# A change to a kernel

A Trainium2 kernel in raw Bass. Each change is traced through the code before it is run; then its result is given, and at the end why.

## The inputs

From the reference program:

~~~python
kernel_name = 'mk_adaln_d2_jaxref_r8_0a7223'
~~~

The reference program's inputs, by name, type and shape:

~~~text
L0_attn_x: float32 [4, 512, 256]
L0_attn_Wq: float32 [256, 256]
L0_attn_Wkv: float32 [32, 256]
L0_attn_Wo: float32 [256, 256]
L0_ffn_router_weight: float32 [64, 256]
L0_ffn_router_bias: float32 [64]
L0_ffn_expert_bias: float32 [64, 256]
L0_c: float32 [4, 256]
L0_wmod: float32 [256, 1536]
L1_attn_Wq: float32 [2048, 256]
L1_attn_Wk: float32 [2048, 256]
L1_attn_Wv: float32 [2048, 256]
L1_attn_Wo: float32 [256, 2048]
L1_attn_gq: float32 [128]
L1_attn_gk: float32 [128]
L1_ffn_lut: float32 [16]
L1_ffn_gate_idx: int32 [688, 256]
L1_ffn_up_idx: int32 [688, 256]
L1_ffn_down_idx: int32 [256, 688]
L1_c: float32 [4, 256]
L1_wmod: float32 [256, 1536]
~~~

## The kernel

This version passes the check below. Parts that the changes do not touch are left out, as marked.

~~~python
from contextlib import ExitStack
import concourse.bass as bass
from concourse import mybir
F32 = mybir.dt.float32
F32R = mybir.dt.float32r
BF16 = mybir.dt.bfloat16
I32 = mybir.dt.int32
ALU = mybir.AluOpType
ACT = mybir.ActivationFunctionType
AX = mybir.AxisListType
P = 128
NB = 4
SEQ = 512
QT = SEQ // P
D = 256
KT = D // P
NH = 16
HD0 = 16
HD1 = 128
HG = 4
NG = NH // HG
ITEMS = HG * QT
ITEMS0 = NH * QT
NE = 64
TOPK = 8
INTER = 688
MT = -(-INTER // P)
LAST = INTER - (MT - 1) * P
LUT = 16
PIECE = INTER // 2
NMOD = 6
SA, CA, GA, SB, CB, GB = range(NMOD)
NEWTON = 3
# ... lines 34 to 36 left out
EPS = 1e-5
# ... lines 38 to 43 left out
GU = len(UNITS)
SLOTS0 = NG * GU
# ... lines 46 to 50 left out
S_BANKS = (0, 1, 4)
VALUE = TURN + 2
PRE = SLOTS0
PRE_LAG = -PRE - 1
# ... lines 55 to 60 stand in the diff
PT_TILES = PT_STEP * (QT - 1) + QT
SCORE_BANKS = (3, 4, 2)
class Chain:
    def __init__(self, eng, sem):
        self.eng, self.sem, self.base, self.n = eng, sem, 0, 0
    def begin(self, base):
        self.base, self.n = base, 0
# ... lines 68 to 70 left out
    def wait(self):
        self.eng.wait_ge(self.sem, self.base + self.n)
    def step(self, ins):
        self.mark(ins)
        self.wait()
def rsqrt_seed(dve, ch, y, t, v):
    ch.step(dve.tensor_scalar(t.bitcast(I32), v.bitcast(I32), 1, None, ALU.arith_shift_right))
    ch.mark(dve.tensor_scalar(y.bitcast(I32), t.bitcast(I32), -1.0, float(0x5F3759DF), ALU.mult, ALU.add))
def rsqrt_newton(dve, ch, y, t, v):
    ch.wait()
    ch.step(dve.tensor_tensor(t, y, y, ALU.mult))
    ch.step(dve.scalar_tensor_tensor(out=t, in0=t, scalar=-0.5, in1=v, op0=ALU.mult, op1=ALU.mult))
    ch.mark(dve.scalar_tensor_tensor(out=y, in0=t, scalar=1.5, in1=y, op0=ALU.add, op1=ALU.mult))
def at(s, lag, length):
    return [(s - lag - b * SLOTS0, b) for b in range(NB) if 0 <= s - lag - b * SLOTS0 < length]
def f32(ap):
    return ap.bitcast(F32)
def build(nc, a, out):
    x_v = a["x"].rearrange("b (t p) d -> p (b t) d", p=P)
    out_v = out.rearrange("b (t p) d -> p (b t) d", p=P)
# ... lines 91 to 96 stand in the diff
        def sem(name):
# ... lines 98 to 100 left out
        def sb(stack, name, shape, dt=F32):
            return stack.enter_context(nc.sbuf_tensor(name, shape, dt))
        bank = [top.enter_context(nc.psum_tensor(f"bank{i}", [P, 512], F32)) for i in range(8)]
# ... lines 104 to 111 left out
        hN = sb(top, "hN", [P, QT, D])
        hH = sb(top, "hH", [P, KT, SEQ], F32R)
        hL = sb(top, "hL", [P, KT, SEQ], F32R)
        hF = sb(top, "hF", [P, KT, SEQ])
# ... lines 116 to 127 stand in the diff
        qhi = sb(s0, "qhi", [P, 2, SEQ], BF16)
        qmi = sb(s0, "qmi", [P, 2, SEQ], BF16)
        qlo = sb(s0, "qlo", [P, 2, SEQ], BF16)
# ... lines 131 to 139 stand in the diff
        cT = sb(s0, "cT", [P, 2, KT, NB])
        sc = sb(s0, "sc", [P, 2, KT, VW])
        fH = sb(s0, "fH", [P, KT, SEQ], F32R)
# ... lines 143 to 152 stand in the diff
                              ((0, D), (D, P), (D + P, HD0), (D + P + HD0, D), (2 * D + P + HD0, NE)))
        ebias = sb(s0, "ebias", [NE, D])
        rbias = sb(s0, "rbias", [P, NE])
# ... lines 156 to 165 stand in the diff
        oH0 = sb(s0, "oH0", [P, KT, SEQ], F32R)
        oL0 = sb(s0, "oL0", [P, KT, SEQ], F32R)
        lg = sb(s0, "lg", [P, QT, NE])
        ex = sb(s0, "ex", [P, QT, NE + 1])
        rest = sb(s0, "rest", [P, QT, NE])
# ... lines 171 to 204 stand in the diff
        s1.close()
        s2 = ExitStack()
        sg = sb(s2, "sg", [P, 2, SEQ])
# ... lines 208 to 215 stand in the diff
        cols = bank[4][:, 0:2 * 4 * KT * NB].rearrange("p (c i k b) -> p c i k b", c=2, i=4, k=KT)
        def gate(tile, kind, b):
            return tile[:, kind, bass.ds(b, 1), :]
        def mm3(pe, o, wH, wL, mH, mL, start, stop):
            pe.matmul(o, wL, mH, start=start, stop=False)
            pe.matmul(o, wH, mL, start=False, stop=False)
            return pe.matmul(o, wH, mH, start=False, stop=stop)
        class Norm:
# ... lines 224 to 227 left out
            def dve_part(self, part, dve, ch, b, tiles=QT, at=0, carry=False):
# ... lines 229 to 249 left out
                else:
                    ch.wait()
                    dve.scalar_tensor_tensor(out=nb, in0=mv[:, 0:tiles, 0], scalar=-1.0, in1=y, op0=ALU.mult,
                                             op1=ALU.mult).then_inc(self.st, 1)
# ... lines 254 to 266 stand in the diff
                    for t in range(QT):
                        last = pe.transpose(bank[first + k][:, t * P:(t + 1) * P], self.xn[:, t, k * P:(k + 1) * P],
# ... lines 269 to 276 left out
            def act_high(self, act, b, high):
                for k in range(KT):
                    act.wait_ge(self.hm, b * KT + k + 1)
                    act.activation(high[:, k, :], self.hf[:, k, :], ACT.Copy).then_inc(self.hi, 1)
            def dve_low(self, dve, b, high, low):
                for k in range(KT):
                    dve.wait_ge(self.hi, b * KT + k + 1)
                    dve.tensor_tensor(low[:, k, :], self.hf[:, k, :], f32(high[:, k, :]), ALU.subtract).then_inc(self.lo, 1)
            def wait_turned(self, eng, b):
                eng.wait_ge(self.tp, (b + 1) * KT)
            def wait_read(self, eng, b):
# ... lines 288 to 295 stand in the diff
        norm_f1 = Norm("norm_f1", 3, hN, hF, sm)
# ... lines 297 to 300 left out
        silu_c, cols_pe, cols_ready, rows_pe, rows_ready, gates_saved, gates_loaded, ebg_ready = map(
# ... lines 302 to 305 left out
        qkv_pe, q_scaled, q_split, q_stored, k_low, k_read, v_read = map(
            sem, ("qkv_pe", "q_scaled", "q_split", "q_stored", "k_low", "k_read", "v_read"))
        dchain = [sem(f"dve_chain{i}") for i in range(6)]
        q_loaded = [sem(f"q_loaded{g}") for g in range(NG)]
        s0_pe, max0, nm_turned, nm_ready, st_pe, exp0, pv0, o_copied, o_turned, oev0 = map(
            sem, ("scores0", "max0", "negmax_turned", "negmax_ready", "scoresT0", "exp0",
                  "pv0", "o_copied", "o_turned", "o0_ready"))
        ot_pe, ot_hi, ot_lo, y0_pe = map(sem, ("oT_pe", "oT_hi", "oT_lo", "y0_pe"))
        r_pe, r_nmax, r_exp, r_w, r_tp, r_wT, r_y, r_read = map(
# ... lines 315 to 322 stand in the diff
        s1_pe, max1, exp1, nrm1, t1_pe, ev1, pv1, o1_hi, o1_lo, y1_pe, x1_add = map(
            sem, ("scores1", "max1", "exp1", "normed1", "turned1", "pT1_ready", "pv1", "o1_hi", "o1_lo",
# ... lines 325 to 331 left out
        def vector_carrier(dve):
            dve.memset(pad[:, carriers[0]:carriers[0] + 1], 0.0)
            carriers[0] += 1
# ... lines 335 to 362 left out
        def _(sp):
# ... lines 364 to 390 left out
            def load_negmax(b, g):
                sp.wait_ge(nm_turned, b * NG + g + 1)
# ... lines 393 to 398 stand in the diff
            for b in range(NB):
# ... lines 400 to 409 left out
                    load_q(b + 1, 0)
# ... lines 411 to 440 stand in the diff
                    sp.dma_start(out_v[:, bass.ds(b * QT + 2 * t2, 2), :], xb(b, 2 * t2, 2)).then_inc(stored, 16)
            sp.wait_ge(stored, NB * 2 * 16)
        @block.gpsimd
        def _(pool):
# ... lines 445 to 468 left out
            for tile, i, kind in ((gate0, 0, GA0), (gate0, 1, GC0), (gate1, 0, GA1), (gate1, 1, GB1)):
                pool.dma_start(tile[:, i, :, :].rearrange("p b d -> p (b d)"),
                               gates[kind].to_broadcast([P, NB * D])).then_inc(gates_loaded, 16)
            pool.wait_ge(gates_loaded, 6 * 16)
# ... lines 473 to 478 stand in the diff
                        pool.wait_ge(y0_gated, b * 2 + t2 + 1)
                        pool.tensor_tensor(xb(b, 2 * t2, 2), xb(b, 2 * t2, 2), yg0[:, t2, :, :], ALU.add).then_inc(x0_add, 1)
                elif n == 25:
                    norm_f0.wait_turned(pool, b)
                    for t2 in range(2):
                        rows = hN[:, 2 * t2:2 * t2 + 2, :]
# ... lines 485 to 501 left out
            jobs += [(a["idx_down"][m * P:min((m + 1) * P, INTER), :], min(P, INTER - m * P), D, 2 * KT * INTER + m * D)
                     for m in range(MT)]
# ... lines 504 to 509 stand in the diff
                if i:
# ... lines 511 to 518 left out
                pool.dma_start(wffn_saved[:, to:to + cols], gacc[:, 0:cols]).then_inc(gat_dma, 16)
# ... lines 520 to 526 stand in the diff
            strips += [(2 * KT * INTER + j * (MT * D // 2), wdH[:, j * MT // 2:(j + 1) * MT // 2, :],
                        wdL[:, j * MT // 2:(j + 1) * MT // 2, :]) for j in range(2)]
            for i, (frm, hi, lo) in enumerate(strips):
                cols = INTER if i < 2 * KT else MT * D // 2
                raw = wraw[:, 0:cols]
# ... lines 532 to 541 left out
        def _(act):
# ... lines 543 to 549 left out
            def pre0(n, b):
# ... lines 551 to 568 left out
                elif n == 12:
                    act.wait_ge(qkv_pe, b * (KT + 2) + KT + 1)
                    act.wait_ge(k_read, b)
                    act.activation(khi[:, :], bank[6][:, :], ACT.Copy).then_inc(k_hi, 1)
# ... lines 573 to 581 stand in the diff
            act.wait_ge(cols_pe, 1)
# ... lines 583 to 587 left out
            act.wait_ge(cols_pe, 2)
            copy_cols(1, 4)
            act.wait_ge(cols_ready, 4)
            def after0(n, b):
                last = b == NB - 1
                if n == 4:
                    act.wait_ge(y0_pe, b * 2)
# ... lines 595 to 604 stand in the diff
                    else:
                        act.wait_ge(rows_pe, 2)
                    norm_f0.act_mod(act, b)
# ... lines 608 to 618 stand in the diff
                        act.activation(ex[:, t, 0:NE], lg[:, t, :], ACT.Exp, bias=rsm[:, 0, t:t + 1],
                                       accum_out=rsm[:, 1, t:t + 1]).then_inc(r_exp, 1)
# ... lines 621 to 630 stand in the diff
                elif n == 59:
                    if not last:
                        act.wait_ge(h1_stored, b * 32)
                    norm_a1.act_high(act, b, hH2 if last else hH)
                elif n == 62:
                    norm_a1.wait_ready(act, b)
# ... lines 637 to 652 stand in the diff
                    w = SEQ - k * P
                    act.wait_ge(st_pe, b * SLOTS0 + i + 1)
# ... lines 655 to 665 left out
                for n, b in at(s, PRE_LAG, PRE):
                    if b:
# ... lines 668 to 685 stand in the diff
                    dst = (qT, kT)[u % 2][:, :, t * P:(t + 1) * P]
                    act.activation(dst, bank[u % 3][:, :].rearrange("p (h t) -> p h t", h=HG), ACT.Copy,
                                   scale=1.0 if u % 2 else gqk[:, 2:3]).then_inc(tr_act, 1)
                for s in range(ITEMS + LAG1 + 2):
                    i = s - LAG1
                    if 0 <= i < ITEMS:
                        h, t = i // QT, i % QT
                        act.wait_ge(t1_pe, it * ITEMS + i + 1)
                        act.wait_ge(pv1, it * HG + max(h - 1, 0))
                        tiles = pT1[:, h % 2, :].rearrange("p (a q) -> p a q", q=P)
                        act.activation(tiles[:, t:t + PT_STEP * t + 1:PT_STEP, :],
                                       bank[5 + i % 2][:, 0:(t + 1) * P].rearrange("p (k q) -> p k q", q=P),
                                       ACT.Copy).then_inc(ev1, 1)
                    if s < ITEMS:
                        i = s
                        n = (i % QT + 1) * P
                        act.wait_ge(max1, it * ITEMS + i + 1)
                        act.wait_ge(t1_pe, it * ITEMS + max(i - 3, 0))
                        act.activation(probs[:, i % 4, 0:n], bank[SCORE_BANKS[i % 3]][:, 0:n], ACT.Exp,
                                       bias=negmax[:, i:i + 1], accum_out=sums[:, i:i + 1]).then_inc(exp1, 1)
                    if norm and s == NORM_PARTS:
                        norm_f1.act_scale(act, 0, 1)
                    i = s - LAG1 - 2
                    if i >= 0 and i % QT == QT - 1:
                        h = i // QT
# ... lines 711 to 725 stand in the diff
                    act.wait_ge(f_h, b * MT + max(m - 1, 0))
# ... lines 727 to 743 left out
        def _(dve):
# ... lines 745 to 779 left out
            dve.scalar_tensor_tensor(out=gffn[VW:2 * VW, 0:D], in0=bank[3][VW:2 * VW, D:2 * D], scalar=1.0, in1=gb,
                                     op0=ALU.add, op1=ALU.mult).then_inc(rows_ready, 1)
            dve.tensor_tensor(gffn[VW:2 * VW, D:2 * D], bank[3][VW:2 * VW, 0:D], gb, ALU.mult).then_inc(rows_ready, 1)
            def after0(n, b):
                ch = ch_after
                last = b == NB - 1
                if n in (5, 6):
                    k = n - 5
                    dve.wait_ge(ot_hi, b * KT + k + 1)
                    dve.tensor_tensor(oL0[:, k, :], bank[6 + k][:, :], f32(oH0[:, k, :]), ALU.subtract).then_inc(ot_lo, 1)
# ... lines 790 to 809 left out
                elif n == 17:
# ... lines 811 to 817 stand in the diff
                                              rbias[:, :].rearrange("p (one e) -> p one e", one=1).to_broadcast([P, QT, NE]), ALU.add))
# ... lines 819 to 829 left out
                elif n == 35:
                    ch.mark(dve.reciprocal(rsm[:, 2, :], rsm[:, 1, :]))
                    ch.wait()
# ... lines 833 to 840 stand in the diff
# ... lines 841 to 855 left out
                elif n == 51:
                    norm_a1.dve_part(5, dve, ch, b)
# ... lines 858 to 873 stand in the diff
                    t = QT - 1 - j
                    w = (t + 1) * P
                    to = g * ITEMS + h * QT + t
# ... lines 877 to 903 left out
                for n, b in at(s, PRE_LAG, PRE):
                    if b:
# ... lines 906 to 912 stand in the diff
                    dve.tensor_tensor(ytmp[:, :, :], bank[5 + t2][:, :].rearrange("p (t d) -> p t d", d=D),
                                      gate(gate1, 0, b).to_broadcast([P, 2, D]), ALU.mult).then_inc(y1_gated, 1)
# ... lines 915 to 947 stand in the diff
                        n = (i % QT + 1) * P
                        dve.wait_ge(rsum1, it * ITEMS + i + 1)
# ... lines 950 to 961 left out
                    if i >= 0 and i % QT == QT - 1:
                        h = i // QT
                        dve.wait_ge(o1_hi, it * HG + h + 1)
                        dve.tensor_tensor(oL1[:, h, :], bank[7][:, :], f32(oH1[:, h, :]),
# ... lines 966 to 984 stand in the diff
# ... lines 985 to 1006 left out
        def _(pe):
# ... lines 1008 to 1066 left out
            def after0(n, b):
# ... lines 1068 to 1090 left out
                elif n in (28, 29):
# ... lines 1092 to 1102 stand in the diff
                elif n == 38:
# ... lines 1104 to 1120 left out
                elif n == 57:
# ... lines 1122 to 1127 stand in the diff
                    w = SEQ - k * P
# ... lines 1129 to 1174 left out
                for n, b in at(s, PRE_LAG, PRE):
                    if b:
# ... lines 1177 to 1182 stand in the diff
                    for h in range(HG):
                        if t == 0:
                            pe.wait_ge(o1_lo, it * HG + h + 1)
                        last = mm3(pe, bank[5 + t // 2][:, (t % 2) * D:(t % 2 + 1) * D], oH1[:, h, rows], oL1[:, h, rows],
# ... lines 1187 to 1210 stand in the diff
                    if u >= 3:
                        pe.wait_ge(tr_act, it * 2 * QT + u - 2)
                    for h in range(HG):
# ... lines 1214 to 1219 stand in the diff
# ... lines 1220 to 1238 left out
                    if 0 <= i and i % QT == QT - 1:
# ... lines 1240 to 1242 left out
                        for k in range(QT):
                            at = (PT_STEP * k + k) * P
# ... lines 1245 to 1258 stand in the diff
            def swiglu(b, following):
# ... lines 1260 to 1283 left out
RSQRT_STEPS = 2 + 3 * NEWTON
N1_STEPS = 5 + 1 + RSQRT_STEPS
# ... lines 1286 to 1292 left out
    for s, part in enumerate(K_SLOT):
        kmask[s * HD0:(s + 1) * HD0, part] = 1
    wk, wv = i["L0_attn_Wkv"][:HD0], i["L0_attn_Wkv"][HD0:]
    wqkv = np.stack([i[f"L1_attn_W{c}"].T for c in "qkv"]).reshape(3, KT, P, NG, HG * HD1)
# ... lines 1297 to 1325 left out
~~~

## The check

Each version is built for the chip and then run in the instruction-level simulator with its race detector on. The run must end, and the outputs must be finite and agree with the reference within bounds. A version can fail by a data race, a semaphore race, a deadlock, NaN or inf, wrong values, a read of memory that it has not written, or a refusal by the build. The simulator fills memory that was never written with NaN and refuses most reads of bytes that still belong to an earlier tile. The race detector takes semaphore waits and drains, with what follows from them, as order. Queue order serves between TensorE's matmuls and transposes, except in the row-tile case below; on another engine it does not order a compute instruction's write after an earlier compute instruction's read, whatever the distance. It also counts as data races, when nothing orders them, two engines on one PSUM bank and 32-partition quadrant, reads included; two matmuls from different row tiles of one tiling mode into one bank and quadrant; and two Pool instructions in which different Q7 cores both read or both write the same 16 partitions, the cores being counted from each operand's start partition. A wait on an engine's compute instruction covers its earlier compute instructions. Most reads of SBUF or PSUM bytes last written under another tensor's name are refused, padding included.

## Change 1, to the kernel above

~~~diff
--- before.py
+++ after.py
@@ -55,6 +55,14 @@
 AFTER = SLOTS0 + VALUE + 1
 CHAIN = 63
 Q_ORDER = (1, 0)
+EARLY_PE = {4: (0, 1), 10: (2, 3, 4, 5), 22: (6, 7, 8), 30: (9, 10, 11)}
+EARLY_ACT = {5: (0, 1), 12: (2, 3, 4, 5), 26: (6, 7, 8), 34: (9, 10, 11)}
+EARLY_DVE = {12: (0, 1), 19: (2, 3, 4, 5), 36: (6, 7)}
+EARLY_NORM = 53
+WCH = 384
+WQKV = 3 * KT * HG * HD1
+W_PARTS = tuple((o, WCH) for o in range(0, WQKV, WCH)) + tuple((WQKV + h * D, D) for h in range(HG))
+WALL = WQKV + HG * D
 VW = 32
 LAG1 = 3
 PT_STEP = QT - 1
@@ -91,6 +99,7 @@
     q_parts = nc.dram_tensor("q_parts", (3, D, NB * SEQ), BF16).ap()
     h1_saved = nc.dram_tensor("h1_saved", (NB, P, 2 * KT * SEQ), F32).ap()
     gates = nc.dram_tensor("gates", (6, 1, NB * D), F32).ap()
+    w1_saved = nc.dram_tensor("w1_saved", (NG, 2, P, WALL), F32).ap()
     wffn_saved = nc.dram_tensor("wffn_saved", (P, 2 * KT * INTER + MT * D), F32).ap()
     with ExitStack() as top:
         sems = {}
@@ -116,12 +125,14 @@
         gqk = sb(top, "gqk", [P, 3])
         stats = sb(top, "stats", [P, NB * QT, 6])
         mv = sb(top, "mv", [P, NB * QT, 2])
-        sm = sb(top, "sm", [P, 4, 2 * ITEMS])
+        sm = sb(top, "sm", [P, 4, QT])
+        sm1 = sb(top, "sm1", [P, 3, 2 * ITEMS])
         negmax = sb(top, "negmax", [P, ITEMS0])
         sums = sb(top, "sums", [P, ITEMS0])
         rsum = sb(top, "rsum", [P, ITEMS0])
         probs = sb(top, "probs", [P, 4, SEQ])
-        ytmp = sb(top, "ytmp", [P, 2, D])
+        ytmps = sb(top, "ytmps", [P, 2, 2, D])
+        ytmp = ytmps[:, 0, :, :]
         lut1 = sb(top, "lut1", [P, LUT])
         s0 = ExitStack()
         wmod = sb(s0, "wmod", [P, 2, KT, NMOD * D])
@@ -131,9 +142,14 @@
         khi = sb(s0, "khi", [P, SEQ], BF16)
         kmi = sb(s0, "kmi", [P, SEQ], BF16)
         qst = sb(s0, "qst", [P, NH * SEQ], BF16)
+        kst = sb(s0, "kst", [P, NB * SEQ], BF16)
+        klo = sb(s0, "klo", [P, SEQ])
+        q32 = sb(s0, "q32", [P, KT, SEQ])
+        vS = sb(s0, "vS", [P, NB * QT, VW])
+        pT0 = [probs] + [sb(s0, f"pT0_{j}", [P, HG, SEQ - j * P]) for j in range(1, QT)]
+        hA = sb(s0, "hA", [P, QT, D])
+        hFA = sb(s0, "hFA", [P, KT, SEQ])
         gate0 = sb(s0, "gate0", [P, 2, NB, D])
-        gsign = sb(s0, "gsign", [P, D])
-        gmag = sb(s0, "gmag", [P, D])
         grows = sb(s0, "grows", [P, D])
         gffn = sb(s0, "gffn", [2 * VW, 2 * D])
         ebg = sb(s0, "ebg", [NE + 1, NB, D])
@@ -143,10 +159,14 @@
         fL = sb(s0, "fL", [P, KT, SEQ], F32R)
         ones = sb(s0, "ones", [P, P])
         smA = sb(s0, "smA", [P, 4, NB * QT])
-        hA = sb(s0, "hA", [P, QT, D])
-        hFA = sb(s0, "hFA", [P, KT, SEQ])
         W0N = D + P + HD0 + D + NE
-        w0 = sb(s0, "w0", [P, KT, W0N])
+        s0w = ExitStack()
+        w0 = sb(s0w, "w0", [P, KT, W0N])
+        s0w.close()
+        sraw0 = sb(s0, "sraw0", [P, WCH])
+        shi0 = sb(s0, "shi0", [P, WCH], F32R)
+        slo0 = sb(s0, "slo0", [P, WCH], F32R)
+        sb(s0, "w0_rest", [P, KT * W0N - 3 * WCH])
         w0H = sb(s0, "w0H", [P, KT, W0N], F32R)
         w0L = sb(s0, "w0L", [P, KT, W0N], F32R)
         WQ, WK, WV, WO, WR = (slice(o, o + n) for o, n in
@@ -156,10 +176,6 @@
         kmask = sb(s0, "kmask", [P, 4])
         nmp = sb(s0, "nmp", [P, NMP, ITEMS], BF16)
         nmt = sb(s0, "nmt", [P, NMP * ITEMS], BF16)
-        q32 = sb(s0, "q32", [P, KT, SEQ])
-        klo = sb(s0, "klo", [P, SEQ])
-        kst = sb(s0, "kst", [P, NB * SEQ], BF16)
-        vS = sb(s0, "vS", [P, NB * QT, VW])
         rsum0_t = sb(s0, "rsum0_t", [P, QT, HG, 1])
         oRaw = sb(s0, "oRaw", [P, SEQ])
         oTok = sb(s0, "oTok", [P, QT, D])
@@ -171,34 +187,34 @@
         top8 = sb(s0, "top8", [P, QT, TOPK])
         rsm = sb(s0, "rsm", [P, 4, QT])
         wT = sb(s0, "wT", [NE + 1, SEQ])
-        pT0 = [probs] + [sb(s0, f"pT0_{j}", [P, HG, SEQ - j * P]) for j in range(1, QT)]
         wf = sb(s0, "wf", [P, KT * SEQ])
         wft = sb(s0, "wft", [P, KT * SEQ])
-        yg0 = wmod[:, 1, 0, 0:2 * 2 * D].rearrange("p (y t d) -> p y t d", y=2, d=D)
-        gb64 = wmod[0:NE, 1, 1, 0:NB * D].rearrange("p (b d) -> p b d", d=D)
+        yg0 = ytmps
+        gsign, gmag = (ytmps[:, 1, i, :] for i in range(2))
+        gb64 = hN[0:NE, :, :]
         hH2, hL2 = (w[:, 0:KT * SEQ].bitcast(F32R).rearrange("p (k t) -> p k t", k=KT) for w in (wf, wft))
         s0.close()
         s1 = ExitStack()
         wgH = sb(s1, "wgH", [P, 3 * KT, HG * HD1], F32R)
         wgL = sb(s1, "wgL", [P, 3 * KT, HG * HD1], F32R)
-        woH = sb(s1, "woH", [P, HG, D], F32R)
-        woL = sb(s1, "woL", [P, HG, D], F32R)
-        wo = sb(s1, "wo", [P, HG, D])
-        wg = sb(s1, "wg", [P, 3 * KT, HG * HD1])
         qk = sb(s1, "qk", [P, QT, 2, HG * HD1])
+        v1 = sb(s1, "v1", [P, QT, HG * HD1])
         qkst = sb(s1, "qkst", [P, QT * 2 * HG, 6])
         qT = sb(s1, "qT", [P, HG, SEQ])
         kT = sb(s1, "kT", [P, HG, SEQ])
-        v1 = sb(s1, "v1", [P, QT, HG * HD1])
+        woH = sb(s1, "woH", [P, HG, D], F32R)
+        woL = sb(s1, "woL", [P, HG, D], F32R)
         pT1 = sb(s1, "pT1", [P, 2, PT_TILES * P])
         oH1 = sb(s1, "oH1", [P, HG, SEQ], F32R)
         oL1 = sb(s1, "oL1", [P, HG, SEQ], F32R)
-        sg1 = ExitStack()
-        gidx = sb(sg1, "gidx", [P, PIECE], I32)
-        gacc = sb(sg1, "gacc", [P, PIECE])
-        gtmp = sb(sg1, "gtmp", [P, PIECE])
-        sg1.close()
+        sraw1 = sb(s1, "sraw1", [P, WCH])
+        shi1 = sb(s1, "shi1", [P, WCH], F32R)
+        slo1 = sb(s1, "slo1", [P, WCH], F32R)
+        gidx = sb(s1, "gidx", [P, PIECE], I32)
+        gacc = sb(s1, "gacc", [P, PIECE])
+        gtmp = sb(s1, "gtmp", [P, PIECE])
         wguH = sb(s1, "wguH", [P, 2, KT, MT * P], F32R)
+        wguL = sb(s1, "wguL", [P, 2, KT, MT * P], F32R)
         wdH = sb(s1, "wdH", [P, MT, D], F32R)
         wdL = sb(s1, "wdL", [P, MT, D], F32R)
         wraw = sb(s1, "wraw", [P, max(INTER, MT * D // 2)])
@@ -208,8 +224,6 @@
         hf = sb(s2, "hf", [P, 2, SEQ])
         hmH = sb(s2, "hmH", [P, MT, SEQ], F32R)
         hmL = sb(s2, "hmL", [P, MT, SEQ], F32R)
-        sb(s2, "as_wo", [P, HG, D])
-        wguL = sb(s2, "wguL", [P, 2, KT, MT * P], F32R)
         s2.close()
         def xb(b, t, n=1):
             return x[:, bass.ds(b * QT + t, n), :]
@@ -254,13 +268,14 @@
             def dve(self, dve, ch, b, tiles=QT, at=0):
                 for part in range(NORM_PARTS):
                     self.dve_part(part, dve, ch, b, tiles, at)
-            def act_scale(self, act, b, ready, at=0):
+            def act_scale(self, act, b, ready, at=0, tiles=range(QT)):
                 act.wait_ge(self.st, ready)
-                for i in range(QT):
+                for i in tiles:
                     last = act.activation(self.xn[:, i, :], x[:, b * QT + i, :], ACT.Identity,
                                           bias=self.small[:, 3, at + i:at + i + 1],
                                           scale=self.small[:, 2, at + i:at + i + 1])
-                last.then_inc(self.h, 1)
+                if QT - 1 in tiles:
+                    last.then_inc(self.h, 1)
             def pe(self, pe, b, first=6):
                 pe.wait_ge(self.h, b + 1)
                 for k in range(KT):
@@ -288,8 +303,6 @@
                 eng.wait_ge(self.hm, (b + 1) * KT)
             def wait_ready(self, eng, b):
                 eng.wait_ge(self.lo, (b + 1) * KT)
-        def f0_high_low(b):
-            return (fH, fL) if b + 1 < NB else (hH, hL)
         norm_a0 = Norm("norm_a0", 0, hA, hFA, smA)
         norm_f0 = Norm("norm_f0", 1, hN, hF, sm)
         norm_a1 = Norm("norm_a1", 2, hN, hF, sm)
@@ -315,8 +328,10 @@
             sem, ("route_pe", "route_max", "route_exp", "route_w", "route_tp", "route_wT", "route_y", "route_read"))
         h1_stored = sem("h1_stored")
         gat, gat_dma = sem("gathered"), sem("gathered_dma")
-        w1_loaded, w1_hi, w1_lo, h1_loaded, gqk_ready = map(
-            sem, ("w1_loaded", "w1_hi", "w1_lo", "h1_loaded", "gqk_ready"))
+        w1_loaded, wo_loaded, h1_loaded, gqk_ready = map(
+            sem, ("w1_loaded", "wo_loaded", "h1_loaded", "gqk_ready"))
+        part_loaded, part_hi, part_lo, w1_stored = map(
+            sem, ("w1_part_loaded", "w1_part_hi", "w1_part_lo", "w1_stored"))
         p1_pe, p1_act, p1_dve, qk_norm = map(
             sem, ("proj1", "proj1_copied", "proj1_stats", "qk_normed"))
         tr_pe, tr_act = sem("qkT_pe"), sem("qkT_ready")
@@ -393,6 +408,10 @@
                 rows = qst[SHIFT:ROWS0, g * HG * SEQ:(g + 1) * HG * SEQ].rearrange("p (i j q) -> p i j q", j=QT, q=VW)
                 for j in range(QT):
                     sp.dma_start(rows[:, :, j, :], nmt[j * VW:(j + 1) * VW, :]).then_inc(nm_ready, 16)
+            def load_w1(g):
+                sp.wait_ge(w1_stored, (g + 1) * len(W_PARTS) * 32)
+                for i, to in enumerate((wgH, wgL)):
+                    sp.dma_start(f32(to[:, :, :]).rearrange("p k n -> p (k n)"), w1_saved[g, i, :, 0:WQKV]).then_inc(w1_loaded, 16)
             store_q(0)
             for g in range(NG):
                 load_q(0, g)
@@ -411,30 +430,30 @@
                 load_negmax(b, 2)
                 if b + 1 < NB:
                     load_q(b + 1, 1)
+                if b == 1:
+                    load_w1(0)
             load_negmax(NB - 1, NG - 1)
-            def load_w1(g):
-                sp.dma_start(wg[:, :, :], a["wqkv"][g].rearrange("p (k n) -> p k n", k=3 * KT)).then_inc(w1_loaded, 16)
-                sp.dma_start(wo[:, :, :], a["wo1"][g].rearrange("(h p) n -> p h n", p=P)).then_inc(w1_loaded, 16)
             def load_h1(b):
                 sp.dma_start(f32(hH[:, :, :]).rearrange("p k t -> p (k t)"), h1_saved[b, :, 0:KT * SEQ]).then_inc(h1_loaded, 16)
                 sp.dma_start(f32(hL[:, :, :]).rearrange("p k t -> p (k t)"), h1_saved[b, :, KT * SEQ:]).then_inc(h1_loaded, 16)
-            sp.wait_ge(st_pe, NB * SLOTS0)
-            load_w1(0)
-            sp.wait_ge(r_pe, NB)
+            def load_wo(g):
+                for i, to in enumerate((woH, woL)):
+                    sp.dma_start(f32(to[:, :, :]).rearrange("p h n -> p (h n)"), w1_saved[g, i, :, WQKV:]).then_inc(wo_loaded, 16)
             sp.wait_ge(h1_stored, (NB - 1) * 32)
             load_h1(0)
             sp.wait_ge(h1_stored, NB * 32)
-            def load_later_h1(g):
-                with sp.Fori(1, NB) as b:
+            load_wo(0)
+            for g in range(NG):
+                for b in range(1, NB):
                     sp.wait_ge(p1_pe, (g * NB + b) * 3 * QT)
                     load_h1(b)
-            with sp.Fori(0, NG - 1) as g:
-                load_later_h1(g)
-                sp.wait_ge(w1_lo, (g + 1) * (3 * KT + HG))
-                load_w1(g + 1)
-                sp.wait_ge(p1_pe, (g + 1) * NB * 3 * QT)
-                load_h1(0)
-            load_later_h1(NG - 1)
+                    if b == 1 and g:
+                        sp.wait_ge(y1_pe, g * NB * 2)
+                        load_wo(g)
+                if g + 1 < NG:
+                    sp.wait_ge(p1_pe, (g + 1) * NB * 3 * QT)
+                    load_h1(0)
+                    load_w1(g + 1)
             with sp.Fori(0, NB) as b:
                 for t2 in range(2):
                     sp.wait_ge(x2_add, b * 2 + t2 + 1)
@@ -473,6 +492,24 @@
             pool.wait_ge(loaded_misc, 48)
             pool.tensor_tensor(ebg[0:NE, :, :], ebias[:, :].rearrange("p (one d) -> p one d", one=1).to_broadcast([NE, NB, D]),
                                gb64[:, :, :], ALU.mult).then_inc(ebg_ready, 1)
+            def split_w1(g, raw, hi, lo):
+                wo = a["wo1"][g].rearrange("(h p) n -> p h n", p=P)
+                for c, (col, cols) in enumerate(W_PARTS):
+                    i = g * len(W_PARTS) + c
+                    src = a["wqkv"][g, :, col:col + cols] if col < WQKV else wo[:, (col - WQKV) // D, :]
+                    if i:
+                        pool.wait_ge(part_lo, i)
+                    pool.dma_start(raw[:, 0:cols], src).then_inc(part_loaded, 16)
+                    pool.wait_ge(part_loaded, (i + 1) * 16)
+                    if i:
+                        pool.wait_ge(w1_stored, i * 32)
+                    pool.tensor_copy(hi[:, 0:cols], raw[:, 0:cols]).then_inc(part_hi, 1)
+                    pool.wait_ge(part_hi, i + 1)
+                    pool.tensor_tensor(lo[:, 0:cols], raw[:, 0:cols], f32(hi[:, 0:cols]), ALU.subtract).then_inc(part_lo, 1)
+                    pool.wait_ge(part_lo, i + 1)
+                    for k, part in enumerate((hi, lo)):
+                        pool.dma_start(w1_saved[g, k, :, col:col + cols], f32(part[:, 0:cols])).then_inc(w1_stored, 16)
+            split_w1(0, sraw0, shi0, slo0)
             def after0(n, b):
                 if n == 12:
                     for t2 in range(2):
@@ -504,6 +541,8 @@
             pool.wait_ge(norm_a1.lo, NB * KT)
             pool.wait_ge(h1_stored, NB * 32)
             for i, (src, rows, cols, to) in enumerate(jobs):
+                if i in (0, 4, 8):
+                    split_w1(1 + i // 4, sraw1, shi1, slo1)
                 part, acc, tmp = gidx[0:rows, 0:cols], gacc[0:rows, 0:cols], gtmp[0:rows, 0:cols]
                 pool.dma_start(part, src).then_inc(loaded_idx, 16)
                 pool.wait_ge(loaded_idx, (i + 2) * 16)
@@ -520,7 +559,6 @@
             pool.wait_ge(h1_stored, NB * 32)
             pool.wait_ge(gat_dma, len(jobs) * 16)
             pool.memset(f32(wguH[:, :, :, INTER:]), 0.0).then_inc(f_zero, 1)
-            pool.wait_ge(w1_lo, NG * (3 * KT + HG))
             pool.memset(f32(wguL[:, :, :, INTER:]), 0.0).then_inc(f_zero, 1)
             strips = [((w * KT + k) * INTER, wguH[:, w, k, 0:INTER], wguL[:, w, k, 0:INTER])
                       for w in range(2) for k in range(KT)]
@@ -573,9 +611,10 @@
                     act.wait_ge(qkv_pe, (b + 1) * (KT + 2))
                     act.activation(vS[:, b * QT:(b + 1) * QT, 0:HD0],
                                    bank[7][:, 0:QT * HD0].rearrange("p (t d) -> p t d", d=HD0), ACT.Copy).then_inc(v_read, 1)
-                elif n == 20 and 0 < b < NB - 1:
-                    norm_a0.wait_turned(act, b)
-                    norm_a0.act_scale(act, b + 1, 2, (b + 1) * QT)
+                elif n in (20, 21) and 0 < b < NB - 1:
+                    if n == 20:
+                        norm_a0.wait_turned(act, b)
+                    norm_a0.act_scale(act, b + 1, 2, (b + 1) * QT, range(2 * n - 40, 2 * n - 38))
             act.wait_ge(loaded_w0, 5 * 16)
             act.activation(w0H[:, :, :], w0[:, :, :], ACT.Copy).then_inc(w0_hi, 1)
             norm_a0.act_scale(act, 0, 1)
@@ -595,10 +634,13 @@
                     for k in range(KT):
                         act.wait_ge(ot_pe, b * KT + k + 1)
                         act.activation(oH0[:, k, :], bank[6 + k][:, :], ACT.Copy).then_inc(ot_hi, 1)
-                elif n == 18:
-                    if b:
-                        norm_a1.wait_turned(act, b - 1)
-                    norm_f0.act_scale(act, b, b + 1)
+                elif n in (18, 19):
+                    if n == 18:
+                        if b:
+                            norm_a1.wait_turned(act, b - 1)
+                        else:
+                            act.wait_ge(ebg_ready, 1)
+                    norm_f0.act_scale(act, b, b + 1, tiles=range(2 * n - 36, 2 * n - 34))
                 elif n == 22:
                     if b:
                         norm_a1.wait_ready(act, b - 1)
@@ -608,11 +650,7 @@
                 elif n == 23:
                     if b:
                         act.wait_ge(r_pe, b)
-                    if last:
-                        act.wait_ge(h1_stored, b * 32)
-                    norm_f0.act_high(act, b, f0_high_low(b)[0])
-                elif n == 27 and last:
-                    split_w1(0, 0, 3 * KT)
+                    norm_f0.act_high(act, b, fH)
                 elif n == 31:
                     act.wait_ge(r_nmax, b + 1)
                     for t in range(QT):
@@ -621,10 +659,8 @@
                 elif n == 39:
                     act.wait_ge(r_tp, b + 1)
                     act.activation(wT[:, :], bank[7][0:NE + 1, :], ACT.Copy).then_inc(r_wT, 1)
-                elif n == 45 and last:
-                    split_w1(0, 3 * KT, 3 * KT + HG)
-                elif n == 53:
-                    norm_a1.act_scale(act, b, b + 1)
+                elif n in (53, 54):
+                    norm_a1.act_scale(act, b, b + 1, tiles=range(2 * n - 106, 2 * n - 104))
                 elif n == 58:
                     norm_f0.wait_ready(act, b)
                     norm_a1.act_mod(act, b)
@@ -637,16 +673,10 @@
                     high, low = (hH2, hL2) if last else (hH, hL)
                     act.dma_start(h1_saved[b, :, 0:KT * SEQ], f32(high[:, :, :]).rearrange("p k t -> p (k t)")).then_inc(h1_stored, 16)
                     act.dma_start(h1_saved[b, :, KT * SEQ:], f32(low[:, :, :]).rearrange("p k t -> p (k t)")).then_inc(h1_stored, 16)
-            def split_w1(g, first=0, last=3 * KT + HG):
-                if first == 0:
-                    act.wait_ge(w1_loaded, (g + 1) * 32)
-                    act.wait_ge(p1_pe, g * NB * 3 * QT)
-                for c in range(first, min(last, 3 * KT)):
-                    act.activation(wgH[:, c, :], wg[:, c, :], ACT.Copy).then_inc(w1_hi, 1)
-                if last > 3 * KT:
-                    act.wait_ge(y1_pe, g * NB * 2)
-                for c in range(max(first, 3 * KT), last):
-                    act.activation(woH[:, c - 3 * KT, :], wo[:, c - 3 * KT, :], ACT.Copy).then_inc(w1_hi, 1)
+            def copy1(it, u):
+                act.wait_ge(p1_pe, it * 3 * QT + u + 1)
+                dst = qk[:, u // 2, u % 2, :] if u < 2 * QT else v1[:, u - 2 * QT, :]
+                act.activation(dst, bank[u % 3][:, :], ACT.Copy).then_inc(p1_act, 1)
             for s in range(-1, (NB - 1) * SLOTS0 + AFTER + CHAIN):
                 for i, b in at(s, TURN, SLOTS0):
                     g, (k, h, heads) = i // GU, UNITS[i % GU]
@@ -668,18 +698,15 @@
                         pre0(n, b)
                 for n, b in at(s, AFTER, CHAIN):
                     after0(n, b)
+                    if b == NB - 1:
+                        for u in EARLY_ACT.get(n, ()):
+                            copy1(0, u)
             act.wait_ge(gqk_ready, 16)
             act.activation(gqk[:, 2:3], gqk[:, 0:1], ACT.Copy, scale=gqk[:, 1:2]).then_inc(gqk_ready, 1)
             act.wait_ge(gqk_ready, 17)
             act.activation(gqk[:, 2:3], gqk[:, 2:3], ACT.Copy, scale=HD1 ** -0.5).then_inc(gqk_ready, 1)
             act.wait_ge(gqk_ready, 18)
-            def round1(it, norm=False):
-                act.wait_ge(tr_pe, it * 2 * QT)
-                act.wait_ge(pv1, it * HG)
-                for u in range(3 * QT):
-                    act.wait_ge(p1_pe, it * 3 * QT + u + 1)
-                    dst = qk[:, u // 2, u % 2, :] if u < 2 * QT else v1[:, u - 2 * QT, :]
-                    act.activation(dst, bank[u % 3][:, :], ACT.Copy).then_inc(p1_act, 1)
+            def attend1(it, norm=False):
                 for u in range(2 * QT):
                     act.wait_ge(tr_pe, it * 2 * QT + u + 1)
                     t = u // 2
@@ -711,15 +738,16 @@
                         act.wait_ge(pv1, it * HG + h + 1)
                         act.wait_ge(y1_pe, it * 2)
                         act.activation(oH1[:, h, :], bank[7][:, :], ACT.Copy).then_inc(o1_hi, 1)
-            def rounds1(g, last=False):
-                with act.Fori(0, NB - 1 if last else NB) as b:
-                    round1(g * NB + b)
-                if last:
-                    round1(g * NB + NB - 1, True)
-            with act.Fori(0, NG - 1) as g:
-                rounds1(g)
-                split_w1(g + 1)
-            rounds1(NG - 1, True)
+            def round1(it, norm=False):
+                act.wait_ge(tr_pe, it * 2 * QT)
+                act.wait_ge(pv1, it * HG)
+                for u in range(3 * QT):
+                    copy1(it, u)
+                attend1(it, norm)
+            attend1(0)
+            with act.Fori(1, NG * NB - 1) as it:
+                round1(it)
+            round1(NG * NB - 1, True)
             def swiglu(b, following):
                 for m in range(MT):
                     act.wait_ge(gu_pe, b * MT + m + 1)
@@ -811,7 +839,7 @@
                     for part in range(5, NORM_PARTS):
                         norm_f0.dve_part(part, dve, ch, b)
                 elif n == 24:
-                    norm_f0.dve_low(dve, b, *f0_high_low(b))
+                    norm_f0.dve_low(dve, b, fH, fL)
                 elif n == 30:
                     dve.wait_ge(r_pe, b + 1)
                     ch.step(dve.tensor_tensor(lg[:, :, :], bank[6][:, 0:QT * NE].rearrange("p (t e) -> p t e", e=NE),
@@ -833,8 +861,6 @@
                     ch.step(dve.tensor_reduce(ex[:, :, NE], ex[:, :, 0:NE], AX.X, ALU.add))
                     dve.tensor_tensor(ex[:, :, :], ex[:, :, :], rsm[:, 2, :].rearrange("p (t one) -> p t one", one=1).to_broadcast([P, QT, NE + 1]),
                                       ALU.mult).then_inc(r_w, 1)
-                elif n == 36 and last:
-                    split_w1(0, slice(0, 3 * KT))
                 elif n in (41, 42):
                     t2 = n - 41
                     dve.wait_ge(r_y, b + 1)
@@ -858,16 +884,35 @@
                 elif n == 52:
                     norm_a1.dve_part(6, dve, ch, b)
                     norm_a1.dve_part(7, dve, ch, b)
-                elif n == 50 and last:
-                    split_w1(0, slice(3 * KT, 3 * KT + HG))
                 elif n == 60:
                     norm_a1.dve_low(dve, b, *((hH2, hL2) if last else (hH, hL)))
-            def split_w1(g, which):
-                for c in range(3 * KT + HG)[which]:
-                    dve.wait_ge(w1_hi, g * (3 * KT + HG) + c + 1)
-                    whole, hi, lo = (w[:, c, :] for w in (wg, wgH, wgL)) if c < 3 * KT else (
-                        w[:, c - 3 * KT, :] for w in (wo, woH, woL))
-                    dve.tensor_tensor(lo, whole, f32(hi), ALU.subtract).then_inc(w1_lo, 1)
+            def stats1(it, u):
+                dve.wait_ge(p1_act, it * 3 * QT + u + 1)
+                vector_carrier(dve)
+                for h in range(HG):
+                    last = dve.bn_stats(qkst[:, u * HG + h, :], qk[:, u // 2, u % 2, h * HD1:(h + 1) * HD1])
+                last.then_inc(p1_dve, 1)
+            def norm1(it):
+                ch = chains[3]
+                ch.begin(it * N1_STEPS)
+                dve.wait_ge(p1_dve, (it + 1) * 2 * QT)
+                v, w = sm1[:, 0, :], sm1[:, 2, :]
+                me, mo = qkst[:, :, 1], qkst[:, :, 4]
+                ch.step(dve.tensor_tensor(v, me, me, ALU.mult))
+                ch.step(dve.tensor_tensor(w, mo, mo, ALU.mult))
+                ch.step(dve.tensor_tensor(v, v, w, ALU.add))
+                ch.step(dve.tensor_tensor(w, qkst[:, :, 2], qkst[:, :, 5], ALU.add))
+                ch.step(dve.scalar_tensor_tensor(out=v, in0=w, scalar=2.0 / HD1, in1=v, op0=ALU.mult, op1=ALU.add))
+                ch.step(dve.tensor_scalar(v, v, 0.5, EPS, ALU.mult, ALU.add))
+                rsqrt_seed(dve, ch, w, sm1[:, 1, :], v)
+                for _ in range(NEWTON):
+                    rsqrt_newton(dve, ch, w, sm1[:, 1, :], v)
+                ch.wait()
+                for u in range(2 * QT):
+                    rows = qk[:, u // 2, u % 2, :].rearrange("p (h d) -> p h d", d=HD1)
+                    r = sm1[:, 2, u * HG:(u + 1) * HG].rearrange("p (h one) -> p h one", one=1)
+                    dve.tensor_tensor(rows, rows, r.to_broadcast([P, HG, HD1]), ALU.mult).then_inc(qk_norm, 1)
+                assert ch.n == N1_STEPS, ch.n
             for s in range(-1, (NB - 1) * SLOTS0 + AFTER + CHAIN):
                 for i, b in at(s, 0, SLOTS0):
                     g, (j, h, heads) = i // GU, UNITS[i % GU]
@@ -906,7 +951,11 @@
                         pre0(n, b)
                 for n, b in at(s, AFTER, CHAIN):
                     after0(n, b)
-            ch = chains[3]
+                    if b == NB - 1:
+                        for u in EARLY_DVE.get(n, ()):
+                            stats1(0, u)
+                        if n == EARLY_NORM:
+                            norm1(0)
             def add_y1(it, b):
                 for t2 in range(2):
                     dve.wait_ge(y1_pe, it * 2 + t2 + 1)
@@ -915,33 +964,7 @@
                     dve.wait_ge(y1_gated, it * 2 + t2 + 1)
                     dve.tensor_tensor(xb(b, 2 * t2, 2), xb(b, 2 * t2, 2), ytmp[:, :, :], ALU.add).then_inc(x1_add, 1)
                     dve.wait_ge(x1_add, it * 2 + t2 + 1)
-            def round1(it, before, norm=False):
-                ch.begin(it * N1_STEPS)
-                for u in range(2 * QT):
-                    dve.wait_ge(p1_act, it * 3 * QT + u + 1)
-                    vector_carrier(dve)
-                    for h in range(HG):
-                        last = dve.bn_stats(qkst[:, u * HG + h, :], qk[:, u // 2, u % 2, h * HD1:(h + 1) * HD1])
-                    last.then_inc(p1_dve, 1)
-                dve.wait_ge(p1_dve, (it + 1) * 2 * QT)
-                v, w = sm[:, 0, :], sm[:, 2, :]
-                me, mo = qkst[:, :, 1], qkst[:, :, 4]
-                ch.step(dve.tensor_tensor(v, me, me, ALU.mult))
-                ch.step(dve.tensor_tensor(w, mo, mo, ALU.mult))
-                ch.step(dve.tensor_tensor(v, v, w, ALU.add))
-                ch.step(dve.tensor_tensor(w, qkst[:, :, 2], qkst[:, :, 5], ALU.add))
-                ch.step(dve.scalar_tensor_tensor(out=v, in0=w, scalar=2.0 / HD1, in1=v, op0=ALU.mult, op1=ALU.add))
-                ch.step(dve.tensor_scalar(v, v, 0.5, EPS, ALU.mult, ALU.add))
-                rsqrt_seed(dve, ch, w, sm[:, 1, :], v)
-                for _ in range(NEWTON):
-                    rsqrt_newton(dve, ch, w, sm[:, 1, :], v)
-                ch.wait()
-                for u in range(2 * QT):
-                    rows = qk[:, u // 2, u % 2, :].rearrange("p (h d) -> p h d", d=HD1)
-                    r = sm[:, 2, u * HG:(u + 1) * HG].rearrange("p (h one) -> p h one", one=1)
-                    dve.tensor_tensor(rows, rows, r.to_broadcast([P, HG, HD1]), ALU.mult).then_inc(qk_norm, 1)
-                if before is not None:
-                    add_y1(it - 1, before)
+            def attend1(it, norm=False):
                 for s in range(ITEMS + LAG1 + 4):
                     i = s - 2
                     if 0 <= i < ITEMS:
@@ -966,19 +989,23 @@
                                           ALU.subtract).then_inc(o1_lo, 1)
                     if norm and s < NORM_PARTS:
                         norm_f1.dve_part(s, dve, chains[5], 0)
-                assert ch.n == N1_STEPS, ch.n
-            def rounds1(g, last=False):
-                round1(g * NB, None)
-                with dve.Fori(1, NB - 1 if last else NB) as b:
+            def round1(it, before, norm=False):
+                for u in range(2 * QT):
+                    stats1(it, u)
+                norm1(it)
+                add_y1(it - 1, before)
+                attend1(it, norm)
+            attend1(0)
+            with dve.Fori(1, NB) as b:
+                round1(b, b - 1)
+            with dve.Fori(1, NG - 1) as g:
+                round1(g * NB, NB - 1)
+                with dve.Fori(1, NB) as b:
                     round1(g * NB + b, b - 1)
-                if last:
-                    round1(g * NB + NB - 1, NB - 2, True)
-            with dve.Fori(0, NG - 1) as g:
-                rounds1(g)
-                split_w1(g + 1, slice(0, 3 * KT))
-                add_y1(g * NB + NB - 1, NB - 1)
-                split_w1(g + 1, slice(3 * KT, 3 * KT + HG))
-            rounds1(NG - 1, True)
+            round1((NG - 1) * NB, NB - 1)
+            with dve.Fori(1, NB - 1) as b:
+                round1((NG - 1) * NB + b, b - 1)
+            round1(NG * NB - 1, NB - 2, True)
             norm_f1.dve_low(dve, 0, hH, hL)
             add_y1(NG * NB - 1, NB - 1)
             ch = chains[5]
@@ -1092,11 +1119,10 @@
                     norm_f0.wait_ready(pe, b)
                     if n == 28 and b + 3 < NB:
                         norm_a0.wait_read(pe, b + 3)
-                    high, low = f0_high_low(b)
                     for t in (2 * (n - 28), 2 * (n - 28) + 1):
                         rows = slice(t * P, (t + 1) * P)
                         for k in range(KT):
-                            last = mm3(pe, bank[6][:, t * NE:(t + 1) * NE], high[:, k, rows], low[:, k, rows],
+                            last = mm3(pe, bank[6][:, t * NE:(t + 1) * NE], fH[:, k, rows], fL[:, k, rows],
                                        w0H[:, k, WR], w0L[:, k, WR], k == 0, k == KT - 1)
                     if n == 29:
                         last.then_inc(r_pe, 1)
@@ -1122,6 +1148,16 @@
                     if b + 1 < NB:
                         pe.wait_ge(y0_gated, (b + 2) * 2)
                     norm_a1.pe(pe, b)
+            def project1(it, u):
+                t, c = (u // 2, u % 2) if u < 2 * QT else (u - 2 * QT, 2)
+                if u >= 3:
+                    pe.wait_ge(p1_act, it * 3 * QT + u - 2)
+                rows = slice(t * P, (t + 1) * P)
+                for k in range(KT):
+                    w = c * KT + k
+                    last = mm3(pe, bank[u % 3][:, :], hH[:, k, rows], hL[:, k, rows], wgH[:, w, :], wgL[:, w, :],
+                               k == 0, k == KT - 1)
+                last.then_inc(p1_pe, 1)
             for s in range(-1, (NB - 1) * SLOTS0 + AFTER + CHAIN):
                 for i, b in at(s, TURN, SLOTS0):
                     g, (k, h, heads) = i // GU, UNITS[i % GU]
@@ -1177,6 +1213,14 @@
                         pre0(n, b)
                 for n, b in at(s, AFTER, CHAIN):
                     after0(n, b)
+                    if b == NB - 1:
+                        for u in EARLY_PE.get(n, ()):
+                            if u == 0:
+                                pe.wait_ge(max0, NB * SLOTS0)
+                                pe.wait_ge(exp0, NB * SLOTS0)
+                                pe.wait_ge(w1_loaded, 32)
+                                pe.wait_ge(h1_loaded, 32)
+                            project1(0, u)
             def out_proj1(it):
                 for t in range(QT):
                     rows = slice(t * P, (t + 1) * P)
@@ -1187,24 +1231,7 @@
                                    woH[:, h, :], woL[:, h, :], h == 0, h == HG - 1)
                     if t % 2:
                         last.then_inc(y1_pe, 1)
-            def round1(g, it, first):
-                pe.wait_ge(w1_lo, g * (3 * KT + HG) + (3 * KT if first else 3 * KT + HG))
-                pe.wait_ge(h1_loaded, (it + 1) * 32)
-                pe.wait_ge(exp1, it * ITEMS)
-                for u in range(3 * QT):
-                    t, c = (u // 2, u % 2) if u < 2 * QT else (u - 2 * QT, 2)
-                    if u >= 3:
-                        pe.wait_ge(p1_act, it * 3 * QT + u - 2)
-                    else:
-                        pe.wait_ge(tr_act, it * 2 * QT)
-                    rows = slice(t * P, (t + 1) * P)
-                    for k in range(KT):
-                        w = c * KT + k
-                        last = mm3(pe, bank[u % 3][:, :], hH[:, k, rows], hL[:, k, rows], wgH[:, w, :], wgL[:, w, :],
-                                   k == 0, k == KT - 1)
-                    last.then_inc(p1_pe, 1)
-                if not first:
-                    out_proj1(it - 1)
+            def turn1(it):
                 pe.wait_ge(p1_act, (it + 1) * 3 * QT)
                 for u in range(2 * QT):
                     pe.wait_ge(qk_norm, it * 2 * QT + u + 1)
@@ -1214,6 +1241,7 @@
                         last = pe.transpose(bank[u % 3][:, h * P:(h + 1) * P],
                                             qk[:, u // 2, u % 2, h * HD1:(h + 1) * HD1], identf[:, :])
                     last.then_inc(tr_pe, 1)
+            def attend1(it):
                 for s in range(ITEMS + LAG1 + 1):
                     if s < ITEMS:
                         i, h, t = s, s // QT, s % QT
@@ -1245,14 +1273,27 @@
                             last = pe.matmul(bank[7][:, k * P:], v1[:, k, h * HD1:(h + 1) * HD1],
                                              pT1[:, h % 2, at:at + (QT - k) * P], start=(k == 0), stop=(k == QT - 1))
                         last.then_inc(pv1, 1)
-            def rounds1(g):
-                round1(g, g * NB, True)
+            def round1(it):
+                pe.wait_ge(h1_loaded, (it + 1) * 32)
+                pe.wait_ge(exp1, it * ITEMS)
+                for u in range(3 * QT):
+                    if u < 3:
+                        pe.wait_ge(tr_act, it * 2 * QT)
+                    project1(it, u)
+                out_proj1(it - 1)
+                turn1(it)
+                attend1(it)
+            turn1(0)
+            attend1(0)
+            pe.wait_ge(wo_loaded, 32)
+            with pe.Fori(1, NB) as b:
+                round1(b)
+            with pe.Fori(1, NG) as g:
+                pe.wait_ge(w1_loaded, g * 32 + 32)
+                round1(g * NB)
+                pe.wait_ge(wo_loaded, g * 32 + 32)
                 with pe.Fori(1, NB) as b:
-                    round1(g, g * NB + b, False)
-            with pe.Fori(0, NG - 1) as g:
-                rounds1(g)
-                out_proj1(g * NB + NB - 1)
-            rounds1(NG - 1)
+                    round1(g * NB + b)
             pe.wait_ge(tr_act, NG * NB * 2 * QT)
             norm_f1.pe(pe, 0, 0)
             out_proj1(NG * NB - 1)
~~~

### Trace

1. The hunks, in order.
- Constants: EARLY_PE/ACT/DVE slot tables, WCH=384, W_PARTS (8+4=12 parts), WALL.
- DRAM: w1_saved. Top level: sm shrinks, sm1 and ytmps are new, ytmp is a view of ytmps.
- s0: kst, klo, q32, vS, pT0, hA, hFA move forward; gsign, gmag, yg0 become views of ytmps; gb64 becomes hN. w0 is closed, and sraw0/shi0/slo0 lie on it.
- s1: wg and wo go; order is wgH, wgL, qk, v1, qkst, qT, kT, woH, woL, pT1...; sraw1 and wguL move in.
- act_scale gains `tiles`; f0_high_low goes, so fH/fL serve every batch.
- Semaphores: wo_loaded, part_loaded, part_hi, part_lo, w1_stored; w1_hi and w1_lo go.
- SP: load_w1 reads w1_saved, load_wo is new, `sp.wait_ge(r_pe, NB)` goes.
- Pool: split_w1(0) before the loop, groups 1 to 3 among the gather jobs.
- ACT, DVE, PE: round 0's projections, copies and statistics (banks 0 to 2) move into the last batch's after0 chain; rounds are re-looped.

2. wgH and wgL against live s0 data. wgH is 6·512·4 = 12288 B, and wgL the same: 24576 B. wmod is 2·2·1536·4 = 24576 B. So the early `load_w1(0)` covers exactly wmod. It waits for w1_stored ≥ 384, incremented by Pool's DMAs, which Pool issues after `pool.wait_ge(gates_loaded, 6 * 16)`. The modulation rows feed those gates, so wmod's products precede it; the intermediate saves are in left-out lines.

3. qk (16384 B) lies on qhi, qmi, qlo, khi, kmi (8192 B) and half of qst; v1 takes the other half; qkst starts on kst. Could ACT write qk while PE still reads qst? copy1 waits `p1_pe`, and project1 follows all scores on PE: at n=4 of batch 3 every unit slot is past. A wait on an engine's compute instruction covers its earlier compute instructions, so the write follows the reads.

4. split_w1 counts. Part 0: DMA, part_loaded 16, copy, part_hi 1, subtract, part_lo 1, two stores give w1_stored 32. Part 5: waits part_lo 5, w1_stored 160. Part 47: part_lo 47, w1_stored 1504; final 1536. Only one pair of stores is out when the next wait is met. Raw is reloaded only after the previous part_lo. Pool touches SBUF only and every operand starts at partition 0.

5. hN as gb64. `act.wait_ge(ebg_ready, 1)` at n==18 for b=0 holds norm_f0's write to hN until Pool has read gb64. That answers the overlap.

6. The removed `act.wait_ge(h1_stored, b * 32)` at n==23. Could batch 3's stores meet SP's `sp.wait_ge(h1_stored, (NB - 1) * 32)`? ACT's copy1(0,0) at n=5 waits p1_pe, PE first waits h1_loaded 32, and SP issues that load only after h1_stored 96. Batch 3's stores come behind that. No confusion, provided the chain can be met at all, which step 7 tests.

7. The early chain itself. At n=4 of batch 3 PE runs, for u == 0:
`pe.wait_ge(h1_loaded, 32)`.
h1_loaded comes only from load_h1; the first is `load_h1(0)`, behind `sp.wait_ge(h1_stored, (NB - 1) * 32)` = 96. Each batch's stores add 32, so 96 needs batches 0, 1 and 2 (batch 3's come later still on ACT's queue). ACT issues batch 2's stores after the n == 62 branch's `norm_a1.wait_ready(act, b)`, so lo must reach 3·KT = 6. lo follows hi, hi follows hm, hm follows act_mod at n==58, which turns on norm_a1.pe(2), the PE transposes at n==57 of batch 2.
Question: does PE reach n=57 of batch 2 before n=4 of batch 3?

8. Slot arithmetic. after0(n, b) runs at s = n + AFTER + b·SLOTS0. Batch 2's n=57 corresponds to batch 3's n = 57 − SLOTS0. It comes before n=4 only if SLOTS0 ≥ 53 (on a tie, `at` lists the lower b first). SLOTS0 = NG·GU = 4·GU, so that needs GU ≥ 14. The UNITS line is left out, but other lines bound it.

9. First bound: units carry `(j, h, heads)` with widths 512, 384, 256, 128 (w = (t+1)·P, or SEQ − k·P). A bank holds 512 fp32. Packing heads gives 4 + 4 + 2 + 1 = 11 units, SLOTS0 = 44. One head each would give 16, SLOTS0 = 64.

10. Second bound, independent: PE's own n==57 branch says `if b + 1 < NB: pe.wait_ge(y0_gated, (b + 2) * 2)`. Pool's `pool.wait_ge(y0_gated, b * 2 + t2 + 1)` shows two increments per batch, so this waits on batch b+1. Those need batch b+1's y0_pe matmuls, hence PE must have issued them before batch b's n=57. They use oL0, which DVE makes at n = 5 and 6, and oH0, which ACT makes at n==4. With 64 slots, batch b+1's n=0 would lie after batch b's n=57 and the passing kernel would block itself. So the chains overlap, and the packed count 44 fits: batch 2's n=57 is batch 3's n=13, with y0 of batch 3 before it.

11. At SLOTS0 = 44, PE's order is: batch 3 n=4 (n=48 of batch 2), where it blocks on h1_loaded 32; nine slots later norm_a1.pe(2). PE's queue carries the wait in program order, so the transposes are not issued. Then tp for batch 2 stays short, ACT's n=58 act_mod has no input, lo stops at 4, batch 2's stores are not issued, h1_stored stays at 64, SP does not load h1, h1_loaded stays 0. The cycle PE → SP → ACT → PE is closed and depends on no timing. ACT in fact blocks sooner, in copy1(0, 0) at n=5 of batch 3, on p1_pe ≥ 1.

12. Could another increment free it? h1_loaded is touched only in load_h1, and h1_stored only by the two ACT DMAs per batch. In the old order PE waited for h1_loaded in round1, after the whole chain loop, so no cycle existed.

13. Remaining places. load_wo(g) waits y1_pe g·8, and PE waits wo_loaded 32g+32 only after round1(g·NB) has issued out_proj1: consistent. vector_carrier calls for statistics rise from 40 to 56 traced columns of pad; pad's width is left out, so nothing rests on it. norm_a1 keeps the same hN for both act_scale halves, and h increments once, at tile 3.

14. Weighing: the overlays and counts examined are ordered by their waits. The wait at n=4 of the last batch asks for a store whose transposes stand later on the same PE queue. The run is expected to stop there, on every schedule; the only softness is that UNITS is unseen, and the n==57 wait bounds it. The forecast is a deadlock.

Verdict before the run: it deadlocks (chance of passing: 7 in 100).

### Result

The version deadlocked.

~~~text
DeadlockException: Deadlock detected!
simulate(): machine quiescent with 56 timeline(s) still parked — deadlock:
  core 0 I-2678: parked on SemWait { wait: SyncWait { sync_type: semaphore, id: 200, ant_name: Some("proj1"), wait_mode: sem_ge_imm, wait_value: Some(1), wait_reg: None }, receive_overhead_ns: 8 }
  core 0 I-307: parked on SemWait { wait: SyncWait { sync_type: semaphore, id: 189, ant_name: Some("h1_stored"), wait_mode: sem_ge_imm, wait_value: Some(96), wait_reg: None }, receive_overhead_ns: 0 }
  core 0 I-4636: parked on SemWait { wait: SyncWait { sync_type: semaphore, id: 180, ant_name: Some("y0_pe"), wait_mode: sem_ge_imm, wait_value: Some(7), wait_reg: None }, receive_overhead_ns: 11 }
  core 0 I-604: parked on SemWait { wait: SyncWait { sync_type: semaphore, id: 145, ant_name: Some("y0_gated"), wait_mode: sem_ge_imm, wait_value: Some(7), wait_reg: None }, receive_overhead_ns: 35 }
[cut]
~~~

## Trying a fix

Steps 7 and 11 found it: ACT parks on `proj1` ≥ 1 and the store wait is `h1_stored` ≥ 96. Slots 4 and 5 precede batch 2's transposes and stores, at batch 3's slots 13 and 18 if `SLOTS0` is 44. The first early slots must move behind those.

~~~diff
--- before.py
+++ after.py
@@ -56,7 +56,7 @@
 CHAIN = 63
 Q_ORDER = (1, 0)
-EARLY_PE = {4: (0, 1), 10: (2, 3, 4, 5), 22: (6, 7, 8), 30: (9, 10, 11)}
-EARLY_ACT = {5: (0, 1), 12: (2, 3, 4, 5), 26: (6, 7, 8), 34: (9, 10, 11)}
-EARLY_DVE = {12: (0, 1), 19: (2, 3, 4, 5), 36: (6, 7)}
+EARLY_PE = {18: (0, 1), 20: (2, 3, 4, 5), 22: (6, 7, 8), 30: (9, 10, 11)}
+EARLY_ACT = {19: (0, 1), 21: (2, 3, 4, 5), 26: (6, 7, 8), 34: (9, 10, 11)}
+EARLY_DVE = {20: (0, 1), 26: (2, 3, 4, 5), 36: (6, 7)}
 EARLY_NORM = 53
 WCH = 384
~~~

PE issues batch 2's transposes before its wait at slot 18, and ACT issues batch 2's stores before its first copy at slot 19. ACT's copies at 21 precede `act_mod` at 22, so units 2 to 8 cannot close a new cycle. Packing within a bank keeps `SLOTS0` at 44 or more. All sequences and counts stay. The risk is a race among the overlays that the deadlock hid, which left-out lines may hold. Chance of passing: 72 in 100.

The patched version passed the check.

The run confirms that the cycle is gone and that nothing it hid fails the check; the patched version was not run on a chip. This cures the fault and keeps the early round. Units 0 to 5 move from PE's slots 4 and 10 to its slots 18 and 20. "must move" is too strong: the 96 guards `hH` and `hL`, which batch 2 still fills and stores. Loading batch 0 into other buffers, with a smaller count, would break this cycle too; that was not tried, and room for them is not shown. `SLOTS0` of "44 or more" is inferred, as `UNITS` is left out.

## Why change 1 failed

A queue issues in program order, so a wait must not depend on work behind it on the same queue. In the passing kernel SP's wait was harmless, since PE waited for `h1_loaded` in `round1`, after the chain loop. A chip would hang too: the Trainium skill's page on debugging hangs lists unsatisfiable semaphore waits as a cause of kernel hangs.

The trace in hindsight. Steps 7, 8, 10 and 11 decide the case and hold. Recounted: 57 − 4 gives `SLOTS0` ≥ 53, so `GU` ≥ 14; 4 + 4 + 2 + 1 = 11 units give 44 slots. Step 9's packing is inferred, as `UNITS` is left out; step 10's `y0_gated` wait supports the order independently. The runs bear out that order, though not the exact count of slots. Step 13 left the width of `pad` open; the patched version makes the same number of `vector_carrier` calls and passes, so that width suffices. The overlays and counts of steps 2 to 6 went through the check only in the patched version, with the early slots later.

To carry over. When work is moved earlier into a software-pipelined loop, follow each wait it brings back to its producer, and from there through the waits that stand ahead of the producer on its own queue, and check that no link of that chain stands later on the waiting engine's own queue, counting slots across overlapping batches.
